# A change to a kernel

A Trainium2 kernel in raw Bass. Each change is traced through the code before it is run; then its result is given, and at the end why.

## The inputs

The reference program's inputs, by name, type and shape:

~~~text
x: float32 [32, 64, 128]
ctx_1024: float32 [32, 64, 128]
mask_Bx1x1xS2_bk0: bool [32, 1, 1, 64]
L0_xattn_Wq: float32 [128, 128]
L0_xattn_Wk: float32 [128, 128]
L0_xattn_Wv: float32 [128, 128]
L0_xattn_Wo: float32 [128, 128]
L0_ffn_router_w: float32 [16, 128]
L0_ffn_router_bias: float32 [16]
L0_ffn_up_proj: float32 [16, 128, 64]
L0_ffn_gate_proj: float32 [16, 128, 64]
L0_ffn_down_proj: float32 [16, 64, 128]
L0_ffn_sh_gate: float32 [128, 128]
L0_ffn_sh_up: float32 [128, 128]
L0_ffn_sh_down: float32 [128, 128]
~~~

## The kernel

This version passes the check below. Parts that the changes do not touch are left out, as marked.

~~~python
from contextlib import ExitStack
import numpy as np
import concourse.bass as bass
from concourse import mybir
F32 = mybir.dt.float32
F32R = mybir.dt.float32r
BF16 = mybir.dt.bfloat16
U8 = mybir.dt.uint8
U32 = mybir.dt.uint32
ALU = mybir.AluOpType
ACT = mybir.ActivationFunctionType
AX_X = mybir.AxisListType.X
P = 128
BATCHES, S, D = 32, 64, 128
HEADS, DK = 16, 8
TOKENS = BATCHES * S
TILES = TOKENS // P
BPT = P // S
HG = HEADS // 2
ROWS = HG * DK
PAIRS = HEADS // 2
DV = DK + 1
PW = 32
EXPERTS, E_DIM = 16, 64
EPAIRS = EXPERTS // 2
UNITS = EPAIRS + 1
GT = 4
GROUPS = TILES // GT
GN = GT * P
LN_EPS = 1e-5
W_MOE = 3 * UNITS * P
W_UNIT = 3 * P
W_STEP = W_MOE // TILES
W_FIRST = 4 * W_STEP
CB_BUFS = 4
SCORE_SCALE = float(DK) ** 0.5
def build_program(nc, x, x_t, ctx_t, mask_row, mask_half, mask_col, w_att, router_bias, w_moe, consts, out):
    stack = ExitStack()
    with stack:
        def sb(name, shape, dt=F32):
            return stack.enter_context(nc.sbuf_tensor(name, shape, dt))
        def sem(name):
            return stack.enter_context(nc.semaphore(name))
        consts_sb = sb("consts_sb", [P, P + HG + 2 + EXPERTS])
        ident_sb = consts_sb[:, 0:P]
        hmask_sb = consts_sb[:, P:P + HG]
        half_mask_sb = consts_sb[:, P + HG:P + HG + 2]
        iota_sb = consts_sb[:, P + HG + 2:]
        bias_sb = sb("bias_sb", [P, EXPERTS])
        w_att_sb = sb("w_att_sb", [P, 4 * D + EXPERTS])
        wq_sb, wk_sb, wv_sb, wo_sb = (w_att_sb[:, i * D:(i + 1) * D] for i in range(4))
        wr_sb = w_att_sb[:, 4 * D:]
        w_moe_sb = sb("w_moe_sb", [P, W_MOE])
        w_hi = sb("w_hi", [P, W_MOE], F32R)
        w_lo = sb("w_lo", [P, W_MOE], F32R)
        x_sb = sb("x_sb", [P, TILES, D])
        q_all = sb("q_all", [P, TILES, 2, S])
# ... lines 58 to 63 left out
        comb_dram = nc.dram_tensor("comb_rows", (2, EXPERTS, TOKENS // 2), F32, kind="Internal").ap()
# ... lines 65 to 72 left out
        any_scale = sb("any_scale", [P, TILES])
# ... lines 74 to 78 left out
        key_sum = [sb(f"key_sum{p}", [P, GT, 2]) for p in range(2)]
        key_mean = [sb(f"key_mean{p}", [P, GT, 2]) for p in range(2)]
        centre = sb("centre", [P, P])
        neg_mean_sb = sb("neg_mean_sb", [P, P])
        wqc_sb = sb("wqc_sb", [P, D])
        stats1 = [sb(f"stats1_{p}", [P, GT, 6]) for p in range(2)]
        mv1 = [sb(f"mv1_{p}", [P, GT, 2]) for p in range(2)]
        rstd1 = [sb(f"rstd1_{p}", [P, GT]) for p in range(2)]
        veps1 = [sb(f"veps1_{p}", [P, GT]) for p in range(2)]
        exp_scale = sb("exp_scale", [P, TILES])
        neg_half = sb("neg_half", [P, GT])
        eps_sb = sb("eps_sb", [P, GT])
        pause = sb("pause", [P, 8])
        q_blk = [sb(f"q_blk{p}", [P, 2, BPT, S]) for p in range(2)]
        k_blk = [sb(f"k_blk{p}", [P, 2, HG, S]) for p in range(2)]
        v_blk = [sb(f"v_blk{p}", [P, BPT, PAIRS, PW]) for p in range(2)]
        pvt_sb = sb("pvt_sb", [P, 2 * P])
        smax = [sb(f"smax{p}", [P, HEADS]) for p in range(2)]
        prob = [sb(f"prob{p}", [P, HEADS * S]) for p in range(2)]
        prob_t = [sb(f"prob_t{p}", [P, PAIRS, P]) for p in range(2)]
        inv_den = [sb(f"inv_den{p}", [P, HEADS]) for p in range(2)]
        att = [sb(f"att{p}", [P, HEADS, DK]) for p in range(2)]
        att_t = [sb(f"att_t{p}", [P, P]) for p in range(2)]
# ... lines 102 to 124 left out
        banks = [stack.enter_context(nc.psum_tensor(f"bank{i}", [P, GN], F32)) for i in range(8)]
        s_x = [sem(f"s_xload{g}") for g in range(GROUPS)]
        s_const = sem("s_const")
# ... lines 128 to 151 left out
        s_half = sem("s_half")
# ... lines 153 to 156 left out
        s_veps1 = sem("s_veps1")
        s_rstd1 = sem("s_rstd1")
        s_escale = sem("s_escale")
        s_v = sem("s_v")
        s_v_sb = sem("s_v_sb")
        s_q = sem("s_q")
        s_q_sb = sem("s_q_sb")
        s_k = sem("s_k")
        s_k_sb = sem("s_k_sb")
        s_blk = sem("s_blk")
        s_vblk = sem("s_vblk")
        s_score = [sem(f"s_score{g}") for g in range(2)]
        s_max = [sem(f"s_max{g}") for g in range(2)]
        s_sub = [sem(f"s_sub{g}") for g in range(2)]
        s_exp = [sem(f"s_exp{g}") for g in range(2)]
        s_pt = [sem(f"s_pt{h}") for h in range(2)]
        s_pt_sb = [sem(f"s_pt_sb{h}") for h in range(2)]
        s_pvt = sem("s_pvt")
        s_pvt_sb = sem("s_pvt_sb")
# ... lines 176 to 226 left out
        score_ps = banks[5:7]
        pt_ps = [banks[7], banks[0]]
        pvt_ps = banks[1][:, 0:2 * P]
# ... lines 230 to 237 left out
        LEAD, TRAIL = -1, 3
        STEPS = 4
        def peel(step, t):
            step(t, t % 2, lambda lag: 0 <= t - lag < TILES)
        def pipeline(eng, step):
            start = TRAIL + 1
            bodies = (TILES - 2 - start) // STEPS
            end = start + bodies * STEPS
            for t in range(LEAD + 1, start):
                peel(step, t)
            with eng.Fori(0, bodies) as i:
                for k in range(STEPS):
                    step(i * STEPS + (start + k), (start + k) % 2, lambda lag: True)
            for t in range(end, TILES):
                peel(step, t)
        def expert_slots(eng, slot, first):
            for m in range(first, UNITS):
                slot(0, m)
            with eng.Fori(0, GROUPS - 1) as i:
                for m in range(UNITS):
                    slot(i + 1, m)
            for m in range(2):
                slot(GROUPS, m)
        def exists(g, m, back=0):
            n = g * UNITS + m - back if isinstance(g, int) else 0
            return 0 <= n < GROUPS * UNITS
        def back_to_buffer(m):
            return {0: 1, 1: 3}.get(m, 2)
        def last_half(h):
            first = (GROUPS - 1) * GT + h * GT // 2
            return slice(first, first + GT // 2)
        def hid_pieces(g, m):
            last_unit = isinstance(g, int) and (g, m) == (GROUPS, 0)
            return [slice(h * GN // 2, (h + 1) * GN // 2) for h in range(2)] if last_unit else [slice(0, GN)]
        def wait_hid(eng, g, m):
            if m == 0:
                eng.wait_ge(s_hid_u, g * UNITS + 1)
            elif m > 0:
                eng.wait_ge(s_hid, g * EPAIRS + m)
            else:
                eng.wait_ge(s_hid, g * EPAIRS + (m + 1))
        def combined(eng, ops, half, written):
            tiles = slice(half * TILES // 2, (half + 1) * TILES // 2)
            eng.wait_ge(s_w_top, half + 1)
            eng.wait_ge(s_marked, half + 1)
            for k, dst in ((0, comb[half]), (1, comb_b[half])):
                last = ops.tensor_tensor(dst[:, :, :], dst[:, :, :],
                                         w_top[:, tiles, k].rearrange("p (o t) -> p o t", o=1)
                                         .broadcast_to([P, EXPERTS, TILES // 2]), ALU.mult)
            last.then_inc(written, 1)
            eng.wait_ge(written, 1)
            ops.tensor_tensor(comb[half][:, :, :], comb[half][:, :, :], comb_b[half][:, :, :], ALU.add).then_inc(written, 1)
        def w_slice(w, u, kind):
            c = (3 * u + kind) * P
            return w[:, c:c + P]
        block = stack.enter_context(nc.Block())
        @block.sync
        def _(sp):
            sp.dma_start(consts_sb[:, :], consts).then_inc(s_const, 16)
            sp.dma_start(w_att_sb[:, :], w_att).then_inc(s_wproj, 16)
            for g in range(GROUPS):
                cols = slice(g * GN, (g + 1) * GN)
                sp.dma_start(ctxt_sb[:, cols], ctx_t[:, cols]).then_inc(s_ctxt[g], 16)
                if g > 0:
                    tiles = slice((g - 1) * GT, g * GT)
                    sp.dma_start(x_sb[:, tiles, :], x_view[:, tiles, :]).then_inc(s_x[g - 1], 16)
            sp.dma_start(x_sb[:, 3 * GT:, :], x_view[:, 3 * GT:, :]).then_inc(s_x[3], 16)
            sp.dma_start(w_moe_sb[:, 0:W_FIRST], w_moe[:, 0:W_FIRST]).then_inc(s_wmoe[0], 16)
            sp.dma_start(w_moe_sb[:, W_FIRST:], w_moe[:, W_FIRST:]).then_inc(s_wmoe[1], 16)
            def result_out(n):
                sp.wait_ge(s_y, n + 1)
                tiles = slice(n * GT, (n + 1) * GT) if n < GROUPS - 1 else last_half(n - (GROUPS - 1))
                sp.dma_start(out_view[:, tiles, :], x_sb[:, tiles, :]).then_inc(s_out, 16)
            def weights_out(half):
                sp.wait_ge(s_ct_sb, half + 1)
                sp.dma_start(comb_dram[half].rearrange("e (t n) -> (e t) n", n=P), comb_row[half][:, :])\
                    .then_inc(s_comb_out[half], 16)
                sp.wait_ge(s_comb_out[half], 16)
            def weights_of_pair(g, pair):
                n = g * EPAIRS + pair
                if n >= CB_BUFS:
                    sp.wait_ge(s_hid, n - CB_BUFS + 1)
                cols = slice(g % 2 * GN, (g % 2 + 1) * GN)
                for e in range(2):
                    sp.dma_start(cb[n % CB_BUFS][e * E_DIM:(e + 1) * E_DIM, :],
                                 comb_dram[g // 2, 2 * pair + e:2 * pair + e + 1, cols].broadcast_to([E_DIM, GN]))\
                        .then_inc(s_cb[n % CB_BUFS], 16)
# ... lines 325 to 331 left out
            for h in range(2):
                result_out(GROUPS - 1 + h)
            sp.wait_ge(s_out, 16 * (GROUPS + 1))
        @block.gpsimd
        def _(pool):
            nc.gpsimd.memset(half_sb[:, :], 0.5).then_inc(s_half, 1)
            nc.gpsimd.memset(neg_half[:, :], -0.5).then_inc(s_half, 1)
            nc.gpsimd.memset(eps_sb[:, :], LN_EPS).then_inc(s_half, 1)
            nc.gpsimd.memset(neg_mean_sb[:, :], -1.0 / D).then_inc(s_half, 1)
            for p in range(2):
                nc.gpsimd.memset(v_blk[p][:, :, :, :].rearrange("p b j w -> p (b j w)"), 0.0).then_inc(s_vwide, 1)
            nc.gpsimd.memset(v_all[:, TILES // 2:, :, :, :, :].rearrange("p t b j e d -> p (t b j e d)"), 0.0)\
                .then_inc(s_zero[1], 1)
            pool.wait_ge(s_half, 4)
            def rstd1_of(g):
                p = g % 2
                tiles = slice(g * GT, (g + 1) * GT)
                pool.wait_ge(s_veps1, g + 1)
                nc.gpsimd.tensor_tensor(rstd1[p][:, :], veps1[p][:, :], neg_half[:, :], ALU.pow).then_inc(s_rstd1, 1)
                pool.wait_ge(s_rstd1, g + 1)
                pool.wait_ge(s_any, 2)
                nc.gpsimd.tensor_tensor(exp_scale[:, tiles], rstd1[p][:, :], any_scale[:, tiles],
                                        ALU.mult).then_inc(s_escale, 1)
            def mask_ctx(g):
                cols = slice(g * GN, (g + 1) * GN)
                pool.wait_ge(s_ctxt[g], 16)
                pool.wait_ge(s_share_row, g + 1)
                nc.gpsimd.tensor_tensor(ctxt_sb[:, cols], ctxt_sb[:, cols], share_row[:, cols],
                                        ALU.mult).then_inc(s_ctxv, 1)
            def q_block(t, p, first):
                if not first:
                    pool.wait_ge(s_score[1], t - 1)
                nc.gpsimd.tensor_tensor(
                    q_blk[p][:, :, :, :],
                    q_all[:, bass.ds(t, 1), :, :].rearrange("p o g (c s) -> p (o g) c s", c=1).broadcast_to([P, 2, BPT, S]),
                    half_mask_sb.rearrange("p (o b e) -> p o b e", o=1, e=1).broadcast_to([P, 2, BPT, S]), ALU.mult)
            def k_blocks(t, p):
                for g in range(2):
                    last = nc.gpsimd.tensor_tensor(
                        k_blk[p][:, g, :, :],
                        k_all[:, bass.ds(t, 1), g, :].broadcast_to([P, HG, S]),
                        hmask_sb.rearrange("p (h o) -> p h o", o=1).broadcast_to([P, HG, S]), ALU.mult)
                last.then_inc(s_blk, 1)
            mask_ctx(1)
            pool.wait_ge(s_const, 16)
            pool.wait_ge(s_q_sb, 1)
            pool.wait_ge(s_k_sb, 1)
            q_block(0, 0, first=True)
            k_blocks(0, 0)
            mask_ctx(2)
            rstd1_of(0)
            mask_ctx(3)
            q_block(1, 1, first=True)
            k_blocks(1, 1)
            LOW_WEIGHTS = ((0, 1, 2), (3, 4), (5, 6), (7, 8))
            def low_weights(u):
                cols = slice(u * W_UNIT, (u + 1) * W_UNIT)
                pool.wait_ge(s_w_hi, min(TILES, -(-(u + 1) * W_UNIT // W_STEP)))
                nc.gpsimd.tensor_tensor(w_lo[:, cols], w_moe_sb[:, cols], w_hi[:, cols].bitcast(F32),
                                        ALU.subtract).then_inc(s_w_lo, 1)
            def step(t, p, on):
                if isinstance(t, int) and t <= TRAIL:
                    pool.wait_ge(s_q_sb, (t + 2) // GT + 1)
                    pool.wait_ge(s_k_sb, (t + 2) // GT + 1)
                if on(-2):
                    q_block(t + 2, p, first=False)
                if on(2):
                    pool.wait_ge(s_mv2, t - 1)
                    nc.gpsimd.tensor_tensor(veps2[p][:, :], mv2[p][:, 1:2], eps_sb[:, 0:1], ALU.add).then_inc(s_veps2, 1)
                    pool.wait_ge(s_veps2, t - 1)
                    nc.gpsimd.tensor_tensor(rstd2[p][:, :], veps2[p][:, :], neg_half[:, 0:1],
                                            ALU.pow).then_inc(s_rstd2, 1)
                    pool.wait_ge(s_rstd2, t - 1)
                    pool.wait_ge(s_nmean2, t - 1)
                    nc.gpsimd.tensor_tensor(bias2[p][:, :], neg_mean2[p][:, :], rstd2[p][:, :], ALU.mult).then_inc(s_bias2, 1)
                if on(-2):
                    k_blocks(t + 2, p)
                    if isinstance(t, int) and t < GROUPS - 1:
                        rstd1_of(t + 1)
                    if isinstance(t, int) and t == TRAIL:
                        pool.wait_ge(s_q_sb, GROUPS)
                        pool.wait_ge(s_k_sb, GROUPS)
                elif t - (TILES - 2) < len(LOW_WEIGHTS):
                    for u in LOW_WEIGHTS[t - (TILES - 2)]:
                        low_weights(u)
                if on(2):
                    cols = bass.ds((t - 2) * P, P)
                    pool.wait_ge(s_xt2_hi, t - 1)
                    nc.gpsimd.tensor_tensor(xt2_lo[:, cols], xt2[p][:, :], xt2_hi[:, cols].bitcast(F32),
                                            ALU.subtract).then_inc(s_xt2_lo, 1)
# ... lines 422 to 426 left out
        def _(act):
            act.dma_start(mcol8[:, :], mask_col).then_inc(s_mask_col, 16)
            act.dma_start(mrow8[:, 0:GN], mask_row[:, 0:GN].broadcast_to([P, GN])).then_inc(s_mask_row[0], 16)
            act.dma_start(xt_sb[:, 0:GN], x_t[:, 0:GN]).then_inc(s_xtin[0], 16)
            act.wait_ge(s_half, 1)
            nc.scalar.copy(pause[:, 0:1], half_sb[:, 0:1])
            act.dma_start(mrow8[:, GN:], mask_row[:, GN:].broadcast_to([P, TOKENS - GN])).then_inc(s_mask_row[1], 16)
            for g in range(1, GROUPS):
                cols = slice(g * GN, (g + 1) * GN)
                act.dma_start(xt_sb[:, cols], x_t[:, cols]).then_inc(s_xtin[g], 16)
                if g == 1:
                    for b in range(BPT):
                        act.dma_start(mhalf8[b * ROWS:(b + 1) * ROWS, :, :].rearrange("p t s -> p (t s)"),
                                      mask_half[b:b + 1, :].broadcast_to([ROWS, TILES * S])).then_inc(s_mask_half, 16)
            act.dma_start(bias_sb[:, :], router_bias.broadcast_to([P, EXPERTS])).then_inc(s_bias, 16)
            act.wait_ge(s_wqc, 1)
            nc.scalar.copy(wqc_sb[:, :], wqc_ps).then_inc(s_wqc_sb, 1)
            def shares():
                act.wait_ge(s_share, 1)
                for h in range(2):
                    act.wait_ge(s_zero[h], 1)
                for e in range(2):
                    rows = slice(e * S, (e + 1) * S)
                    nc.scalar.copy(
                        v_all[rows, :, :, :, e, DK].rearrange("p t b j -> p (t b) j"),
                        share_key[rows, :].rearrange("p (c o) -> p c o", o=1).broadcast_to([S, BATCHES, PAIRS]))\
                        .then_inc(s_vden, 1)
            def queries_out(g):
                act.wait_ge(s_q, g + 1)
                nc.scalar.copy(q_all[:, g * GT:(g + 1) * GT, :, :].rearrange("p t g s -> p g t s"),
                               q_ps[:, :].rearrange("p (g t s) -> p g t s", g=2, t=GT)).then_inc(s_q_sb, 1)
            def keys_out(g):
                act.wait_ge(s_k, g + 1)
                nc.scalar.copy(k_all[:, g * GT:(g + 1) * GT, :, :].rearrange("p t g s -> p g t s"),
                               k_ps[g % 2][:, :].rearrange("p (g t s) -> p g t s", g=2, t=GT)).then_inc(s_k_raw, 1)
            def values_out(g):
                act.wait_ge(s_v, g + 1)
                for b in range(BPT):
                    for e in range(2):
                        last = nc.scalar.copy(
                            v_all[e * S:(e + 1) * S, g * GT:(g + 1) * GT, b, :, e, 0:DK],
                            v_ps[b * S:(b + 1) * S, :].rearrange("p (t j e d) -> p t j e d", t=GT, e=2, d=DK)[:, :, :, e, :])
                last.then_inc(s_v_sb, 1)
            def step(t, p, on):
                q = 1 - p
# ... lines 472 to 488 left out
                        .then_inc(s_vblk, 1)
                if on(0):
                    cols = bass.ds(t * W_STEP, W_STEP)
                    nc.scalar.copy(w_hi[:, cols], w_moe_sb[:, cols]).then_inc(s_w_hi, 1)
                def transposed(h):
                    act.wait_ge(s_pt[h], t + 1)
                    nc.scalar.copy(prob_t[p][:, h * GT:(h + 1) * GT, :],
                                   pt_ps[h][:, :].rearrange("p (j q) -> p j q", q=P)).then_inc(s_pt_sb[h], 1)
                def exponentials(g):
                    act.wait_ge(s_escale, min((t + 1) // GT + 1, GROUPS) if isinstance(t, int) else GROUPS)
                    act.wait_ge(s_sub[g], t + 2)
                    nc.scalar.activation(prob[q][:, g * GN:(g + 1) * GN], prob[q][:, g * GN:(g + 1) * GN], ACT.Exp,
                                         scale=exp_scale[:, bass.ds(t + 1, 1)]).then_inc(s_exp[g], 1)
                if on(0):
                    transposed(0)
                if on(2):
                    act.wait_ge(s_bias2, t - 1)
                    nc.scalar.activation(xn2[p][:, :], x_sb[:, bass.ds(t - 2, 1), :].rearrange("p o d -> p (o d)"),
                                         ACT.Identity, scale=rstd2[p][:, :], bias=bias2[p][:, :]).then_inc(s_xn2, 1)
                if on(1):
                    act.wait_ge(s_at, t)
                    nc.scalar.copy(att_t[q][:, :], at_ps[:, 0:P]).then_inc(s_at_sb, 1)
# ... lines 511 to 519 left out
                if on(0):
                    act.wait_ge(s_pvt, t + 1)
                    nc.scalar.copy(pvt_sb[:, :], pvt_ps).then_inc(s_pvt_sb, 1)
                if on(-1):
                    exponentials(1)
            def weights_to_sbuf(half):
                act.wait_ge(s_ct, half + 1)
                nc.scalar.copy(comb_row[half][:, :], ct_ps).then_inc(s_ct_sb, 1)
            def tanh_of(half):
                tiles = slice(half * TILES // 2, (half + 1) * TILES // 2)
                act.wait_ge(s_top_f, (half + 1) * TILES // 2)
                nc.scalar.activation(half_tanh[:, tiles], gap[:, tiles], ACT.Tanh, scale=0.5).then_inc(s_tanh, 1)
                act.wait_ge(s_tanh, half + 1)
                for k, sign in ((0, -0.5), (1, 0.5)):
                    last = nc.scalar.activation(w_top[:, tiles, k], half_tanh[:, tiles], ACT.Identity, scale=sign,
                                                bias=half_sb[:, 0:1])
                last.then_inc(s_w_top, 1)
            for g in range(GROUPS):
                queries_out(g)
# ... lines 539 to 544 left out
            def silu(g, m):
                n, r = g * UNITS + m, m % 2
                act.wait_ge(s_gate, n + 1)
                if exists(g, m, back=2):
                    act.wait_ge(s_hid_u, n - back_to_buffer(m) + 1)
                nc.scalar.activation(sig[r][:, :], gate_ps[r][:, :], ACT.Silu).then_inc(s_sig, 1)
            def high_part(g, m):
                n, k = g * UNITS + m, (m - 1) % 3
                wait_hid(act, g, m - 1)
                if exists(g, m, back=4):
                    act.wait_ge(s_down, n - 3)
                for cols in hid_pieces(g, m):
                    nc.scalar.copy(hid_hi[k][:, cols], hid[k][:, cols]).then_inc(s_hid_hi, 1)
            def slot(g, m):
                if m == 2 and exists(g, m, back=UNITS):
                    act.wait_ge(s_down, g * UNITS)
                    nc.scalar.copy(moe_t[:, :], moe_ps[:, :]).then_inc(s_moe_sb, 1)
                if exists(g, m):
                    silu(g, m)
                if exists(g, m, back=1):
                    high_part(g, m)
                if isinstance(g, int) and (g, m) == (0, UNITS - 1):
                    weights_to_sbuf(1)
# ... lines 568 to 584 left out
            def norm1(g, p):
                dve.wait_ge(s_x[g], 16)
                for i in range(GT):
                    nc.vector.bn_stats(stats1[p][:, i, :], x_sb[:, g * GT + i, :]).then_inc(s_stat1, 1)
                dve.wait_ge(s_stat1, (g + 1) * GT)
                for i in range(GT):
                    last = nc.vector.bn_aggr(mv1[p][:, i, :], stats1[p][:, i, :])
                last.then_inc(s_mv1, 1)
                dve.wait_ge(s_mv1, g + 1)
                if g >= 2:
                    dve.wait_ge(s_rstd1, g - 1)
                nc.vector.tensor_scalar(veps1[p][:, :], mv1[p][:, :, 1], LN_EPS, None, ALU.add).then_inc(s_veps1, 1)
# ... lines 597 to 606 left out
            def share_rows(g):
                cols = slice(g * GN, (g + 1) * GN)
                nc.vector.tensor_tensor(
                    share_row[:, cols].rearrange("p (c s) -> p c s", s=S),
                    share_top[:, g * GT * BPT:(g + 1) * GT * BPT].rearrange("p (c o) -> p c o", o=1)
                    .broadcast_to([P, GT * BPT, S]),
                    mrow8[:, cols].rearrange("p (c s) -> p c s", s=S), ALU.subtract).then_inc(s_share_row, 1)
# ... lines 614 to 651 left out
            def top_two(half):
                experts_marked(half)
            def experts_marked(half):
                tiles = slice(half * TILES // 2, (half + 1) * TILES // 2)
                shape = [P, EXPERTS, TILES // 2]
                iota_bc = iota_sb.rearrange("p (e o) -> p e o", o=1).broadcast_to(shape)
                dve.wait_ge(s_top_f, (half + 1) * TILES // 2)
                for k, dst in ((0, comb[half]), (1, comb_b[half])):
                    last = nc.vector.tensor_tensor(
                        dst[:, :, :], iota_bc, top_f[:, tiles, k].rearrange("p (o t) -> p o t", o=1).broadcast_to(shape),
                        ALU.is_equal)
                last.then_inc(s_marked, 1)
# ... lines 664 to 698 left out
                def row_max(g):
                    dve.wait_ge(s_score[g], t + 2)
                    nc.vector.tensor_reduce(smax[q][:, g * HG:(g + 1) * HG],
                                            score_ps[g][:, :].rearrange("p (h s) -> p h s", s=S), AX_X,
                                            ALU.max).then_inc(s_max[g], 1)
# ... lines 704 to 744 left out
            def result(g):
                rows = x_sb[:, bass.ds(g * GT, GT), :]
                dve.wait_ge(s_yt, g + 1)
                nc.vector.tensor_tensor(rows, yt_ps[:, :].rearrange("p (t d) -> p t d", d=D), rows,
                                        ALU.add).then_inc(s_y, 1)
            def product(g, m):
                n, r = g * UNITS + m, m % 2
                dve.wait_ge(s_sig, n + 1)
                dve.wait_ge(s_up, n + 1)
                dst = hid_u[r] if m > 0 else hid[m % 3]
                nc.vector.tensor_tensor(dst[:, :], sig[r][:, :], up_ps[r][:, :], ALU.mult).then_inc(s_hid_u, 1)
            def low_part(g, m):
                n, k = g * UNITS + m, (m - 1) % 3
                if exists(g, m, back=4):
                    dve.wait_ge(s_down, n - 3)
                for h, cols in enumerate(hid_pieces(g, m)):
                    dve.wait_ge(s_hid_hi, n + h)
                    nc.vector.tensor_tensor(hid_lo[k][:, cols], hid[k][:, cols], hid_hi[k][:, cols].bitcast(F32),
                                            ALU.subtract).then_inc(s_hid_lo, 1)
            def weighted(g, m):
                n, r = g * UNITS + m, m % 2
                dve.wait_ge(s_hid_u, n + 1)
                k = (m - 1) % CB_BUFS
                dve.wait_ge(s_cb[k], 32 * (g * (EPAIRS // CB_BUFS) + (m - 1) // CB_BUFS + 1))
                nc.vector.tensor_tensor(hid[m % 3][:, :], hid_u[r][:, :], cb[k][:, :], ALU.mult).then_inc(s_hid, 1)
            def slot(g, m):
                if exists(g, m):
                    product(g, m)
                if exists(g, m, back=1):
                    low_part(g, m)
                if exists(g, m) and m > 0:
                    weighted(g, m)
                if m == 3 and exists(g, m, back=UNITS):
                    result(g - 1)
# ... lines 779 to 798 left out
        def _(pe):
            def keep_busy(products):
                for _ in range(products):
                    nc.tensor.matmul(score_ps[0][:, 0:P], half_sb[:, :], half_sb[:, :], start=True, stop=True)
            pe.wait_ge(s_half, 1)
            keep_busy(9)
            pe.wait_ge(s_valid, 1)
            nc.tensor.matmul(count_ps[:, 0:BATCHES], half_sb[:, :], valid_key[:, :], start=True,
                             stop=True).then_inc(s_nvalid, 1)
            keep_busy(5)
            pe.wait_ge(s_centre, 1)
            pe.wait_ge(s_wproj, 16)
            nc.tensor.matmul(wqc_ps, centre[:, :], wq_sb, start=True, stop=True).then_inc(s_wqc, 1)
            def heads_of(out, w, src, g):
                cols = src[:, g * GN:(g + 1) * GN].rearrange("p (t b s) -> p t b s", b=BPT, s=S)
                for hg in range(2):
                    for b in range(BPT):
                        last = nc.tensor.matmul(out[b * ROWS:(b + 1) * ROWS, hg * GT * S:(hg + 1) * GT * S],
                                                w[:, hg * ROWS:(hg + 1) * ROWS], cols[:, :, b, :], start=True, stop=True)
                return last
            def queries(g):
                if g == 0:
                    pe.wait_ge(s_wqc_sb, 1)
                else:
                    pe.wait_ge(s_q_sb, g)
                pe.wait_ge(s_xtin[g], 16)
                heads_of(q_ps, wqc_sb, xt_sb, g).then_inc(s_q, 1)
            def keys_values(g):
# ... lines 827 to 835 left out
                for i in range(GT):
                    c = g * GN + i * P
                    last = nc.tensor.matmul(v_ps[:, i * P:(i + 1) * P], ctxt_sb[:, c:c + P], wv_sb, start=True, stop=True)
                last.then_inc(s_v, 1)
            def values_as_rows(t):
                pe.wait_ge(s_pvt_sb, t + 1)
                for g in range(2):
                    last = nc.tensor.transpose(pv_ps[:, g * P:(g + 1) * P], pvt_sb[:, g * P:(g + 1) * P], ident_sb)
                last.then_inc(s_pv, 1)
            def attention_transposed(t, p):
                pe.wait_ge(s_att, t + 1)
                nc.tensor.transpose(at_ps, att[p][:, :, :].rearrange("p h d -> p (h d)"), ident_sb).then_inc(s_at, 1)
            def output_projection(t, p):
                pe.wait_ge(s_at_sb, t + 1)
                nc.tensor.matmul(wo_ps, att_t[p][:, :], wo_sb, start=True, stop=True).then_inc(s_wo, 1)
            def norm_transposed(t, p):
                pe.wait_ge(s_xn2, t + 1)
                if not (isinstance(t, int) and t < 1):
                    pe.wait_ge(s_logit_sb, t)
                nc.tensor.transpose(tail_ps, xn2[p][:, :], ident_sb).then_inc(s_xt2, 1)
            def router(t, p):
                pe.wait_ge(s_xt2_hi, t + 1)
                nc.tensor.matmul(tail_ps[:, 0:EXPERTS], xt2[p][:, :], wr_sb, start=True, stop=True).then_inc(s_logit, 1)
            def step(t, p, on):
                q = 1 - p
                once = isinstance(t, int)
                def transposes(h):
                    pe.wait_ge(s_exp[h], t + 1)
                    for j in range(GT):
                        c = (h * GT + j) * P
                        last = nc.tensor.transpose(pt_ps[h][:, j * P:(j + 1) * P], prob[p][:, c:c + P], ident_sb)
                    last.then_inc(s_pt[h], 1)
                def values(h):
                    pe.wait_ge(s_pt_sb[h], t + 1)
                    for c in range(GT):
                        j = h * GT + c
                        for b in range(BPT):
                            last = nc.tensor.matmul(
                                pvt_ps[c * PW:(c + 1) * PW, h * P + b * S:h * P + (b + 1) * S], v_blk[p][:, b, j, :],
                                prob_t[p][:, j, b * S:(b + 1) * S], start=True, stop=True, tile_position=(0, c * PW))
                    return last
                def scores(g):
                    if not (once and t < 0):
                        pe.wait_ge(s_sub[g], t + 1)
                    nc.tensor.matmul(score_ps[g][:, :], q_blk[q][:, g, :, :].rearrange("p b s -> p (b s)"),
                                     k_blk[q][:, g, :, :].rearrange("p h s -> p (h s)"), start=True,
                                     stop=True).then_inc(s_score[g], 1)
                if on(-1):
                    pe.wait_ge(s_blk, t + 2)
                    scores(0)
                else:
                    pe.wait_ge(s_sub[0], TILES)
                    gate(0, 0)
                    weights_as_rows(0)
                if on(1):
                    if once and t == 1:
                        pe.wait_ge(s_v_sb, GROUPS)
                        pe.wait_ge(s_q_sb, GROUPS)
                        pe.wait_ge(s_k_raw, GROUPS)
                    values_as_rows(t - 1)
                if on(0):
                    transposes(0)
                if on(-1):
                    scores(1)
                else:
                    pe.wait_ge(s_sub[1], TILES)
                    up(0, 0)
                if on(1):
                    if once and t == TILES - 1:
                        pe.wait_ge(s_ct_sb, 1)
                    attention_transposed(t - 1, q)
                if on(0):
                    transposes(1)
                if on(2):
# ... lines 910 to 925 left out
            def three_products(out, w_parts, moving_parts, start, stop):
                (wh, wl), (mh, ml) = w_parts, moving_parts
                for k, (w, moving) in enumerate(((wh, mh), (wh, ml), (wl, mh))):
                    last = nc.tensor.matmul(out, w, moving, start=start and k == 0, stop=stop and k == 2)
                return last
            def sums_as_rows():
                for k in range(GT):
                    last = nc.tensor.transpose(yt_ps[:, k * P:(k + 1) * P], moe_t[:, k * P:(k + 1) * P], ident_sb)
                last.then_inc(s_yt, 1)
            def weights_as_rows(half):
                pe.wait_ge(s_route[half], 2)
                nc.tensor.transpose(ct_ps, comb[half][:, :, :].rearrange("p e t -> p (e t)"), ident_sb).then_inc(s_ct, 1)
            def gate(g, m):
                n, r = g * UNITS + m, m % 2
                if m == 0:
                    pe.wait_ge(s_xt2_lo, g * GT + GT)
                if isinstance(g, int):
                    pe.wait_ge(s_w_lo, m + 1)
                if exists(g, m, back=2):
                    pe.wait_ge(s_sig, n - back_to_buffer(m) + 1)
                three_products(gate_ps[r][:, :], (w_slice(w_hi, m, 0), w_slice(w_lo, m, 0)), x_parts(g),
                               True, True).then_inc(s_gate, 1)
            def up(g, m):
                n, r = g * UNITS + m, m % 2
                if exists(g, m, back=2):
                    pe.wait_ge(s_hid_u, n - back_to_buffer(m) + 1)
                three_products(up_ps[r][:, :], (w_slice(w_hi, m, 1), w_slice(w_lo, m, 1)), x_parts(g),
                               True, True).then_inc(s_up, 1)
            def x_parts(g):
                return xt2_hi[:, bass.ds(g * GN, GN)], xt2_lo[:, bass.ds(g * GN, GN)]
            def slot(g, m):
                if exists(g, m):
                    gate(g, m)
                    up(g, m)
                down(g, m)
                if isinstance(g, int) and (g, m) == (0, UNITS - 1):
                    weights_as_rows(1)
            def down(g, m):
                n = g * UNITS + m
                if exists(g, m, back=2):
# ... lines 966 to 970 left out
                    for h, cols in enumerate(hid_pieces(g, m - 1)):
                        pe.wait_ge(s_hid_lo, n - 1 + h)
                        last = three_products(moe_ps[:, cols], (w_slice(w_hi, u, 2), w_slice(w_lo, u, 2)),
                                              (hid_hi[u % 3][:, cols], hid_lo[u % 3][:, cols]), u == 0,
                                              u == UNITS - 1 and cols.stop == GN)
                    last.then_inc(s_down, 1)
                    if u == 0 and exists(g, m, back=UNITS):
                        sums_as_rows()
# ... lines 979 to 995 left out
            for h in range(2):
                pe.wait_ge(s_moe_sb, GROUPS + h)
                for k in range(GT // 2):
                    c = (h * GT // 2 + k) * P
                    last = nc.tensor.transpose(yt_half[h][:, k * P:(k + 1) * P], moe_t[:, c:c + P], ident_sb)
                last.then_inc(s_yt, 1)
def host_layout(inputs):
    a = {k: np.asarray(v) for k, v in inputs.items()}
# ... lines 1004 to 1007 left out
    def pairs(w):
        return w.transpose(1, 0, 2).reshape(D, EPAIRS, P)
    gate = np.concatenate([a["L0_ffn_sh_gate"].T[:, None, :], pairs(a["L0_ffn_gate_proj"])], axis=1)
    up = np.concatenate([a["L0_ffn_sh_up"].T[:, None, :], pairs(a["L0_ffn_up_proj"])], axis=1)
    down = np.concatenate([a["L0_ffn_sh_down"].T[:, None, :],
                           a["L0_ffn_down_proj"].reshape(EPAIRS, P, D).transpose(1, 0, 2)], axis=1)
    w_moe = np.stack([gate, up, down], axis=2).reshape(P, W_MOE)
    w_att = np.concatenate([a["L0_xattn_" + w].T for w in ("Wq", "Wk", "Wv", "Wo")] + [a["L0_ffn_router_w"].T], axis=1)
    ident = np.eye(P, dtype=np.float32)
    head_of_row = (np.arange(P) % ROWS) // DK
    head_mask = (head_of_row[:, None] == np.arange(HG)[None, :]).astype(np.float32)
    half_mask = (np.arange(P)[:, None] // S == np.arange(2)[None, :]).astype(np.float32)
    iota = np.tile(np.arange(EXPERTS, dtype=np.float32), (P, 1))
    return {
        "x": c(a["x"].reshape(TOKENS, D)), "x_t": c(a["x"].reshape(TOKENS, D).T), "ctx_t": c(ctx.T),
        "mask_row": c(mask.reshape(1, TOKENS)),
        "mask_half": c(mask.reshape(TILES, BPT, S).transpose(1, 0, 2).reshape(BPT, TILES * S)),
        "mask_col": c(np.concatenate([mask.reshape(TILES, P).T, np.concatenate([key_rows, key_rows], axis=0)], axis=1)),
        "w_att": c(w_att), "router_bias": c(a["L0_ffn_router_bias"].reshape(1, EXPERTS)), "w_moe": c(w_moe),
        "consts": c(np.concatenate([ident, head_mask, half_mask, iota], axis=1)),
    }
def kernel(**inputs):
    import concourse.bacc as bacc
    from concourse.bass_utils import run_bass_kernel_spmd
    nc = bacc.Bacc("TRN2", target_bir_lowering=False, num_devices=1)
    arrays = host_layout(inputs)
    args = {n: nc.dram_tensor(n, a.shape, mybir.dt.from_np(a.dtype), kind="ExternalInput").ap()
            for n, a in arrays.items()}
    out = nc.dram_tensor("out", (TOKENS, D), F32, kind="ExternalOutput").ap()
    build_program(nc, out=out, **args)
    r = run_bass_kernel_spmd(nc, [arrays], core_ids=[0])
    return r.results[0]["out"].reshape(BATCHES, S, D)
~~~

## The check

Each version is built for the chip and then run in the instruction-level simulator with its race detector on. The run must end, and the outputs must be finite and agree with the reference within bounds. A version can fail by a data race, a semaphore race, a deadlock, NaN or inf, wrong values, a read of memory that it has not written, or a refusal by the build. The simulator fills memory that was never written with NaN and refuses most reads of bytes that still belong to an earlier tile.

## Change 1, to the kernel above

~~~diff
--- before.py
+++ after.py
@@ -41,11 +41,10 @@
             return stack.enter_context(nc.sbuf_tensor(name, shape, dt))
         def sem(name):
             return stack.enter_context(nc.semaphore(name))
-        consts_sb = sb("consts_sb", [P, P + HG + 2 + EXPERTS])
+        consts_sb = sb("consts_sb", [P, P + HG + EXPERTS])
         ident_sb = consts_sb[:, 0:P]
         hmask_sb = consts_sb[:, P:P + HG]
-        half_mask_sb = consts_sb[:, P + HG:P + HG + 2]
-        iota_sb = consts_sb[:, P + HG + 2:]
+        iota_sb = consts_sb[:, P + HG:]
         bias_sb = sb("bias_sb", [P, EXPERTS])
         w_att_sb = sb("w_att_sb", [P, 4 * D + EXPERTS])
         wq_sb, wk_sb, wv_sb, wo_sb = (w_att_sb[:, i * D:(i + 1) * D] for i in range(4))
@@ -85,11 +84,11 @@
         mv1 = [sb(f"mv1_{p}", [P, GT, 2]) for p in range(2)]
         rstd1 = [sb(f"rstd1_{p}", [P, GT]) for p in range(2)]
         veps1 = [sb(f"veps1_{p}", [P, GT]) for p in range(2)]
-        exp_scale = sb("exp_scale", [P, TILES])
+        exp_scale = [sb(f"exp_scale{b}", [P, TILES]) for b in range(BPT)]
         neg_half = sb("neg_half", [P, GT])
         eps_sb = sb("eps_sb", [P, GT])
         pause = sb("pause", [P, 8])
-        q_blk = [sb(f"q_blk{p}", [P, 2, BPT, S]) for p in range(2)]
+        q_blk = [sb(f"q_blk{p}", [P, 2, S]) for p in range(2)]
         k_blk = [sb(f"k_blk{p}", [P, 2, HG, S]) for p in range(2)]
         v_blk = [sb(f"v_blk{p}", [P, BPT, PAIRS, PW]) for p in range(2)]
         pvt_sb = sb("pvt_sb", [P, 2 * P])
@@ -350,8 +349,12 @@
                 nc.gpsimd.tensor_tensor(rstd1[p][:, :], veps1[p][:, :], neg_half[:, :], ALU.pow).then_inc(s_rstd1, 1)
                 pool.wait_ge(s_rstd1, g + 1)
                 pool.wait_ge(s_any, 2)
-                nc.gpsimd.tensor_tensor(exp_scale[:, tiles], rstd1[p][:, :], any_scale[:, tiles],
-                                        ALU.mult).then_inc(s_escale, 1)
+                for b in range(BPT):
+                    src = slice(b * S, (b + 1) * S)
+                    for hg in range(2):
+                        last = nc.gpsimd.tensor_tensor(exp_scale[b][hg * S:(hg + 1) * S, tiles], rstd1[p][src, :],
+                                                       any_scale[src, tiles], ALU.mult)
+                last.then_inc(s_escale, 1)
             def mask_ctx(g):
                 cols = slice(g * GN, (g + 1) * GN)
                 pool.wait_ge(s_ctxt[g], 16)
@@ -361,10 +364,8 @@
             def q_block(t, p, first):
                 if not first:
                     pool.wait_ge(s_score[1], t - 1)
-                nc.gpsimd.tensor_tensor(
-                    q_blk[p][:, :, :, :],
-                    q_all[:, bass.ds(t, 1), :, :].rearrange("p o g (c s) -> p (o g) c s", c=1).broadcast_to([P, 2, BPT, S]),
-                    half_mask_sb.rearrange("p (o b e) -> p o b e", o=1, e=1).broadcast_to([P, 2, BPT, S]), ALU.mult)
+                q = q_all[:, bass.ds(t, 1), :, :].rearrange("p o g s -> p (o g) s")
+                nc.gpsimd.tensor_tensor(q_blk[p][:, :, :], q, q, ALU.max)
             def k_blocks(t, p):
                 for g in range(2):
                     last = nc.gpsimd.tensor_tensor(
@@ -498,7 +499,7 @@
                     act.wait_ge(s_escale, min((t + 1) // GT + 1, GROUPS) if isinstance(t, int) else GROUPS)
                     act.wait_ge(s_sub[g], t + 2)
                     nc.scalar.activation(prob[q][:, g * GN:(g + 1) * GN], prob[q][:, g * GN:(g + 1) * GN], ACT.Exp,
-                                         scale=exp_scale[:, bass.ds(t + 1, 1)]).then_inc(s_exp[g], 1)
+                                         scale=exp_scale[g][:, bass.ds(t + 1, 1)]).then_inc(s_exp[g], 1)
                 if on(0):
                     transposed(0)
                 if on(2):
@@ -867,22 +868,27 @@
                     last.then_inc(s_pt[h], 1)
                 def values(h):
                     pe.wait_ge(s_pt_sb[h], t + 1)
-                    for c in range(GT):
-                        j = h * GT + c
-                        for b in range(BPT):
+                    for hg in range(2):
+                        for c in range(GT):
                             last = nc.tensor.matmul(
-                                pvt_ps[c * PW:(c + 1) * PW, h * P + b * S:h * P + (b + 1) * S], v_blk[p][:, b, j, :],
-                                prob_t[p][:, j, b * S:(b + 1) * S], start=True, stop=True, tile_position=(0, c * PW))
+                                pvt_ps[c * PW:(c + 1) * PW, hg * P + h * S:hg * P + (h + 1) * S],
+                                v_blk[p][:, h, hg * GT + c, :], prob_t[p][:, h * GT + c, hg * S:(hg + 1) * S],
+                                start=True, stop=True, tile_position=(0, c * PW))
                     return last
-                def scores(g):
-                    if not (once and t < 0):
-                        pe.wait_ge(s_sub[g], t + 1)
-                    nc.tensor.matmul(score_ps[g][:, :], q_blk[q][:, g, :, :].rearrange("p b s -> p (b s)"),
-                                     k_blk[q][:, g, :, :].rearrange("p h s -> p (h s)"), start=True,
-                                     stop=True).then_inc(s_score[g], 1)
+                def scores():
+                    pe.wait_ge(s_blk, t + 2)
+                    for b in range(BPT):
+                        if not (once and t < 0):
+                            pe.wait_ge(s_sub[b], t + 1)
+                    for b in range(BPT):
+                        rows = slice(b * S, (b + 1) * S)
+                        for hg in range(2):
+                            last = nc.tensor.matmul(score_ps[b][hg * S:(hg + 1) * S, :], q_blk[q][rows, hg, :],
+                                                    k_blk[q][rows, hg, :, :].rearrange("p h s -> p (h s)"), start=True,
+                                                    stop=True, tile_position=(b * S, hg * S))
+                        last.then_inc(s_score[b], 1)
                 if on(-1):
-                    pe.wait_ge(s_blk, t + 2)
-                    scores(0)
+                    scores()
                 else:
                     pe.wait_ge(s_sub[0], TILES)
                     gate(0, 0)
@@ -895,9 +901,7 @@
                     values_as_rows(t - 1)
                 if on(0):
                     transposes(0)
-                if on(-1):
-                    scores(1)
-                else:
+                if not on(-1):
                     pe.wait_ge(s_sub[1], TILES)
                     up(0, 0)
                 if on(1):
@@ -1016,7 +1020,6 @@
     ident = np.eye(P, dtype=np.float32)
     head_of_row = (np.arange(P) % ROWS) // DK
     head_mask = (head_of_row[:, None] == np.arange(HG)[None, :]).astype(np.float32)
-    half_mask = (np.arange(P)[:, None] // S == np.arange(2)[None, :]).astype(np.float32)
     iota = np.tile(np.arange(EXPERTS, dtype=np.float32), (P, 1))
     return {
         "x": c(a["x"].reshape(TOKENS, D)), "x_t": c(a["x"].reshape(TOKENS, D).T), "ctx_t": c(ctx.T),
@@ -1024,7 +1027,7 @@
         "mask_half": c(mask.reshape(TILES, BPT, S).transpose(1, 0, 2).reshape(BPT, TILES * S)),
         "mask_col": c(np.concatenate([mask.reshape(TILES, P).T, np.concatenate([key_rows, key_rows], axis=0)], axis=1)),
         "w_att": c(w_att), "router_bias": c(a["L0_ffn_router_bias"].reshape(1, EXPERTS)), "w_moe": c(w_moe),
-        "consts": c(np.concatenate([ident, head_mask, half_mask, iota], axis=1)),
+        "consts": c(np.concatenate([ident, head_mask, iota], axis=1)),
     }
 def kernel(**inputs):
     import concourse.bacc as bacc
~~~

### Trace

1. The hunks in order.
- Constants: `consts_sb` loses the two `half_mask_sb` columns; `iota_sb` now starts at P + HG.
- Buffers: `exp_scale` becomes two [P, TILES] tensors, one per batch `b`; `q_blk[p]` shrinks to [P, 2, S].
- `rstd1_of`: four 64-partition multiplies, the last one incrementing `s_escale`.
- `q_block`: `max(q, q)` replaces the masked broadcast.
- `exponentials(g)`: scale comes from `exp_scale[g]`.
- `values(h)`: new indices of `pvt_ps`, `v_blk` and `prob_t`.
- `scores()`: four 64x64-tile products into banks 5 and 6, both sets of waits moved to the start; the later `scores(1)` call goes.
- Host: `half_mask` leaves `consts`.

2. Constants. Host width is 128 + 8 + 16 = 152, and `consts_sb` is [P, 128 + 8 + 16] = 152. `iota_sb` is columns 136 to 151, sixteen values, which `experts_marked` rearranges to 16 experts. The only printed user of `half_mask_sb` was the old `q_block`. Space falls: `q_blk` goes from 256 to 128 floats in each of two buffers, against 16 more floats for `exp_scale`.

3. Layout of queries and keys. `heads_of` writes `out[b * ROWS:(b + 1) * ROWS, hg * GT * S:...]`, so partition b*64 + head*8 + d holds batch b, and the free dims hold hg, tile, s. `q_all[:, ds(t,1), :, :]` rearranged is [P, 2, S], the shape of `q_blk[p][:, :, :]`. max(q, q) is q for finite q. Both inputs and the output are SBUF fp32, so GpSimd has no PSUM operand. Without the half mask, could one batch leak into the other? The contraction is now limited to `rows = slice(b * S, (b + 1) * S)`: rows 0 to 63 for b = 0, 64 to 127 for b = 1. Those are exactly one batch each, so the mask is not needed.

4. Score product shapes. Stationary `q_blk[q][rows, hg, :]` is [64, 64]; moving `k_blk[q][rows, hg, :, :]` is [64, 8*64 = 512]; output is [64, 512] fp32, one bank. The tile position is (b*64, hg*64): row from the operands' start partition, column from the output's start partition. The four values are (0,0), (0,64), (64,0), (64,64), each agreeing with its slices. `k_blk` keeps the head mask, so column h*64 + s is head h of group hg.

5. Do different row tiles write one bank? The Trainium skill's PSUM page warns that two TensorE writes from different row tiles into one bank x quadrant collide. Here row tile b = 0 writes only `score_ps[0]` (bank 5), and b = 1 only `score_ps[1]` (bank 6). Inside one bank, hg = 0 writes quadrants 0 and 1, hg = 1 quadrants 2 and 3, from the same row tile. The `start=True` of hg = 1 therefore clears no bits of hg = 0. `keep_busy` also writes bank 5, with full-array products, but its ten-odd products precede the centring, query and key products that lead through semaphores to `s_blk` >= 1. No overlap remains there.

6. Completion of scores. `last.then_inc(s_score[b], 1)` sits on hg = 1 only. Is hg = 0 also complete? The Trainium skill's tensor-engine page states that matmuls complete in program order, tiles of the array included, so a single increment on the last tile is sound. Each `s_score` gains one per tile, as before. Tile 0 gives 1, tile 1 gives 2, tile 15 gives 16; `row_max(g)` waits `t + 2` for tile t + 1.

7. Reuse of `score_ps`. At step -1 neither `s_sub` wait is made. At step 0, tile 1 waits both at 1, so both subtracts of tile 0 are done. At step 6 both are at 7; at step 14, both at 15. Step 15 takes the else paths, with `s_sub[0]` and `s_sub[1]` at 16 before `gate(0, 0)` and `up(0, 0)`. No wait was dropped.

8. Can the earlier `s_sub[1]` wait close a cycle? At PE step t it needs the subtract of tile t, half 1. That reads scores issued in PE step t - 1 and writes `prob[t % 2]`, whose former tile t - 2 was transposed in PE step t - 2. ACT agrees: `exponentials(1)` at the end of its step t - 1 waits `s_sub[1]` at t + 1. On PE, everything of step t - 1 is already issued. The part of the DVE step between `row_max` and the subtract is left out, so its other waits cannot be read; the visible stage lags (`on(1)` for at, `on(2)` for norm) ask PE only for work of the same numbered step. No visible edge leads from that subtract to `transposes(0)` or `values_as_rows` of PE step t.

9. Does anyone use `s_score[1]` as proof that `transposes(0)` of the same step finished? The printed waiters are `row_max` and `q_block`. `q_block(t + 2)` waits t + 1, which is the scores of tile t, the last reader of `q_blk[p]` and `k_blk[p]`. The b = 1 increment comes after all four products, and `k_blocks` follows on Pool. Half 1 of `prob[q]` for tile t + 1 replaces tile t - 1, transposed in step t - 1, still ahead of the moved scores. Those reuses stay ordered.

10. Exp scale. Output partition of `score_ps[b]` is hg*64 + query. `exp_scale[b][hg * S:(hg + 1) * S, tiles]` takes `rstd1[p][src, :]` and `any_scale[src, tiles]` with src = b*64..b*64+63. All 128 partitions of both tensors get written: (b,hg) = (0,0), (0,1), (1,0), (1,1), shapes [64, 4]. ACT reads column t + 1 of `exp_scale[g]`, with g now being b. That matches.

11. Is the shifted Pool operation sound? For (0,1), inputs start at partition 0 and the output at 64; for (1,0) the reverse. Both inputs start together in each. The Trainium skill describes native 16-partition slices but does not say that input and output starts must agree for `tensor_tensor`. The Pool warning about reads of another core's writes is met by `pool.wait_ge(s_rstd1, g + 1)` before reading `rstd1`. `any_scale` is behind `s_any` >= 2. The four outputs are disjoint, and no Pool instruction reads them. Only the last increments `s_escale`: each core finishes its share of one instruction before the next, so completion on all eight implies the earlier three. Its count stays one per group, 1 to 4. Legality of the shift is the residual doubt.

12. Probabilities through the transpose. `prob` columns g*512 + h*64 + s now mean batch g, head h of a group; partition is hg*64 + query. `transposes(h)` takes 128-column chunks, so `prob_t[p][:, h * GT + c, hg*64 + query]` has partition e*64 + key for head hg*8 + 2c + e in batch h. The pair is hg*4 + c. `v_blk[p][:, h, hg * GT + c, :]` is batch h with that pair, on partitions e*64 + key. Output rows are c*32, columns hg*128 + h*64. Old columns were group*128 + batch*64, with the same row block. The values consumers see an unchanged `pvt_ps`; `pv_ps` and `att` stay keyed by batch and query.

13. Coverage of `pvt_ps`. `values(0)` writes columns 0-63 and 128-191 in all four quadrants, `values(1)` 64-127 and 192-255. All 256 columns are filled before the copy `pvt_sb`. Every product is a complete start/stop group on row tile 0 with 128 contraction rows, so bit clearing loses nothing. `values(0)` now reads pairs 4 to 7 of batch 0 early; the waits on `s_vblk` stand in left-out lines. ACT does the copy incrementing `s_vblk` ahead of `transposed(0)` in its step, and `values(0)` waits `s_pt_sb[0]` at t + 1.

14. Row maxima. `smax[q][:, g*8:...]` now holds batch g's eight heads for the group on that partition. Any subtract matching half g to its eight maxima gives a row-constant shift, which cancels against the denominator column of `v_all`. The subtract is left out, but its half stays g. Key masking enters keys and values earlier and is untouched.

15. Weighing. No certain fault appears. The riskiest new access is the pair of 64-row tiles writing scores, closed by `score_ps[b][hg * S:(hg + 1) * S, :]`, which gives each row tile its own bank. Behind it stand the partition-shifted Pool multiply (build refusal) and a hidden DVE wait or hidden mask use. The forecast is that the version should pass.

Verdict before the run: it passes the check (chance of passing: 80 in 100).

### Result

The version was refused by the build.

~~~text
AssertionError: tensor_tensor on nc.gpsimd: max with in0 dt.float32, in1 dt.float32 and out dt.float32 has no Pool-engine datapath: with a floating-point out the Pool engine runs only pow, or add, subtract and mult on floating-point inputs (neuron-cc: NCC_IBIR766 "the Pool engine only supports pow/add/subtract/mult for float TensorTensor", or NCC_IXCG966 / NCC_IXCG083 when in0 is a 32- or 64-bit integer); use nc.vector.tensor_tensor
  line 1040, in kernel: build_program(nc, out=out, **args)
  line 334, in build_program: @block.gpsimd
  line 380, in _: q_block(0, 0, first=True)
  line 368, in q_block: nc.gpsimd.tensor_tensor(q_blk[p][:, :, :], q, q, ALU.max)
~~~

## Trying a fix

The message refuses a Pool `tensor_tensor` whose op is max with in0, in1 and out all float32. With a floating-point output Pool runs only pow, or add, subtract and mult on floating-point inputs. It names the first call, `q_block(0, 0, first=True)`, and in it the line `nc.gpsimd.tensor_tensor(q_blk[p][:, :, :], q, q, ALU.max)`, which the change put in place of an allowed `ALU.mult`. Step 3 checked shape, value and memory, not whether Pool has the operation. A repair has to move the [P, 2, S] queries unchanged and stay on Pool, because `q_block` has no increment of its own: `s_blk` comes from the later `k_blocks`. The suggested `nc.vector` would need new semaphores. Every other printed Pool `tensor_tensor` uses mult, subtract, add or pow, so no second place needs it.

~~~diff
--- before.py
+++ after.py
@@ -366,5 +366,5 @@
                     pool.wait_ge(s_score[1], t - 1)
                 q = q_all[:, bass.ds(t, 1), :, :].rearrange("p o g s -> p (o g) s")
-                nc.gpsimd.tensor_tensor(q_blk[p][:, :, :], q, q, ALU.max)
+                nc.gpsimd.tensor_copy(q_blk[p][:, :, :], q)
             def k_blocks(t, p):
                 for g in range(2):
~~~

A plain Pool copy gives the same float32 values without the refused operation. It stays behind `s_q_sb` and `s_score[1]` and ahead of the `s_blk` increment, so no count or space total changes. The build stopped at this line, so later new code is untested: the shifted multiplies in `rstd1_of`, the 64-row tiles in `scores`, and the earlier `s_sub[1]` wait against left-out vector lines. Those are the remaining doubt; passing is more likely. Chance of passing: 77 in 100.

The patched version failed with a data race.

~~~text
RaceCondition: Serialization hazard (Pool instruction with Q7 core 0 reading SBUF partitions 64-79 then Pool instruction with Q7 core 4 reading SBUF partitions 64-79): the earlier instruction is Pool instruction #22 and engine Pool is only synchronized with Pool instructions through #18 when the current instruction issues; two Q7 cores both reading, or both writing, the same 16 SBUF partitions at the same time can corrupt data and hang the Pool engine (seen on trn2 hardware). Make the Pool engine wait for the earlier instruction's completion before it issues the current one.
Earlier instruction:
I-202 :  PL TensorTensor out=[dt.float32@exp_scale1_set+1024:[[16, 64], [1, 4]]] in=[dt.float32@rstd1_0_set+256:[[4, 64], [1, 4]], dt.float32@any_scale_set+1024:[[16, 64], [1, 4]]] op=AluOpType.mult  update:S[s_escale]++1
Current instruction:
[cut]
~~~

### A second try, on top of the first

The refused operation is gone; the first try's cause held, and a second fault that it hid now shows. The message is a Pool core hazard. Earlier instruction #22 writes `exp_scale1` from offset 1024 = 64 * 16 and reads `rstd1_0` from 256 = 64 * 4: the last multiply of `rstd1_of(0)`, b = 1, hg = 1. Q7 cores are counted from the operand's start partition, so core 0 reads partitions 64-79. The current instruction is cut off; in the code `mask_ctx(3)` follows, reading all 128 partitions, with core 4 on 64-79. Its waits cover no multiply; Pool is known complete only through #18, which fits the pow. The four multiplies use cores 0-3 alike, so they agree among themselves. The change's 64-partition split set this off. A wait on `s_escale` inside `rstd1_of` covers every call.

~~~diff
--- before.py
+++ after.py
@@ -356,4 +356,5 @@
                                                        any_scale[src, tiles], ALU.mult)
                 last.then_inc(s_escale, 1)
+                pool.wait_ge(s_escale, g + 1)
             def mask_ctx(g):
                 cols = slice(g * GN, (g + 1) * GN)
~~~

The calls run for g = 0 to 3 and each adds one, so `g + 1` is reached by Pool's own earlier instruction and closes no cycle. Completion of the last multiply covers the three before it on the same cores, and every later full-width Pool instruction then starts after them. The wait on `s_rstd1` already guards the entry. Still untested are the 64-row score tiles and the earlier `s_sub[1]` wait against left-out vector lines. Chance of passing: 80 in 100.

The patched version passed the check.

The run confirms the `tensor_copy` and the wait on `s_escale` together under the check; the patched version was not run on a chip. It also clears the new score tiles and the earlier `s_sub` wait there. The two patches together cure both faults and give up an overlap: Pool no longer starts its next instruction beside the multiplies. Both the shifted multiplies and the unmasked queries stay. No other printed Pool instruction starts at partition 64.

## Why change 1 failed

The rule comes from the build: an operation has to exist on the engine for its dtypes, and Pool's `tensor_tensor` has no floating-point `max`. Before the change `q_block` used a masked `ALU.mult`, which is permitted.

The second fault has its own rule. The Q7 cores of a Pool compute instruction are counted from the operand's start partition, and two cores must not both read, or both write, the same 16 partitions at once. Program order on Pool does not keep them apart; a wait on the earlier instruction's completion does. Before the change every printed Pool compute instruction covered all 128 partitions, so each core kept to its own 16.

On a chip. The build refuses this version, so no program exists and nothing reaches a chip.

The trace in hindsight. Step 3 went wrong. It says "Both inputs and the output are SBUF fp32, so GpSimd has no PSUM operand" and passes the instruction on memory and shape. It took `max` as available without checking the operation against engine and dtype. Knowing the builder's rule, the `ALU.max` line alone gives the refusal. That the other printed Pool `tensor_tensor` calls use only four other operations is a hint, not proof.

Step 11 missed the second fault. It says "The four outputs are disjoint, and no Pool instruction reads them", which settles the data and not which core touches which partitions. It asked about the shift between input and output, yet the multiply that the message names is unshifted: all its operands start at partition 64. It guarded the entry through `s_rstd1` but did not ask what follows the last multiply.

Step 15 ranked the score tiles as the riskiest access and expected at most a build refusal from the multiplies. The build accepted them, the race detector objected to their cores, and the score tiles stand in the patched version, which passed.

To carry over. When a change gives a Pool `tensor_tensor` a new ALU operation, check that operation with its input and output dtypes against what the engine runs, apart from shape and memory: a floating-point copy written as `max(q, q)` is refused. When it makes a Pool operand start at another partition, count the Q7 cores from that start, and wherever, in another Pool instruction, neighbouring or not, another core also reads, or also writes, the same 16 partitions, wait for the earlier instruction's completion before the later one issues.
